# A change to a kernel

A Trainium2 kernel in raw Bass. Each change is traced through the code before it is run; then its result is given, and at the end why.

## The inputs

From the reference program:

~~~python
kernel_name = 'mk_xattn_seq_d2_seqx_r8_09b8d9'
~~~

The reference program's inputs, by name, type and shape:

~~~text
x: float32 [16, 128, 256]
ctx_2048: float32 [16, 128, 256]
L0_xattn_Wq: float32 [128, 128]
L0_xattn_Wk: float32 [128, 128]
L0_xattn_Wv: float32 [128, 128]
L0_xattn_Wo: float32 [128, 128]
L0_xattn_ln_q_g: float32 [128]
L0_xattn_ln_q_b: float32 [128]
L0_xattn_ln_kv_g: float32 [128]
L0_xattn_ln_kv_b: float32 [128]
L0_xattn_ffn_ln_g: float32 [128]
L0_xattn_ffn_ln_b: float32 [128]
L0_xattn_W1: float32 [128, 256]
L0_xattn_b1: float32 [256]
L0_xattn_W2: float32 [256, 128]
L0_xattn_b2: float32 [128]
L1_xattn_ln1_w: float32 [256]
L1_xattn_ln1_b: float32 [256]
L1_xattn_ln2_w: float32 [256]
L1_xattn_ln2_b: float32 [256]
L1_xattn_maa_x: float32 [256]
L1_xattn_maa_w1: float32 [256, 160]
L1_xattn_maa_w2: float32 [5, 32, 256]
L1_xattn_maa_stack: float32 [1, 5, 256]
L1_xattn_time_decay: float32 [256]
L1_xattn_td_w1: float32 [256, 64]
L1_xattn_td_w2: float32 [64, 256]
L1_xattn_u: float32 [32, 8, 1]
L1_xattn_Wr: float32 [256, 256]
L1_xattn_Wk: float32 [256, 256]
L1_xattn_Wv: float32 [256, 256]
L1_xattn_Wg: float32 [256, 256]
L1_xattn_Wo: float32 [256, 256]
L1_xattn_gn_w: float32 [256]
L1_xattn_gn_b: float32 [256]
L1_xattn_ffn_maa_k: float32 [256]
L1_xattn_ffn_maa_r: float32 [256]
L1_xattn_Wfk: float32 [256, 256]
L1_xattn_Wfr: float32 [256, 256]
L1_xattn_Wfv: float32 [256, 256]
~~~

## The kernel

This version passes the check below. Parts that the changes do not touch are left out, as marked.

~~~python
import math
import struct
import numpy as np
import concourse.bass as bass
from concourse import mybir
from contextlib import ExitStack
from dataclasses import dataclass
F32 = mybir.dt.float32
BF16 = mybir.dt.bfloat16
ACT = mybir.ActivationFunctionType
ALU = mybir.AluOpType
AX_X = mybir.AxisListType.X
NB, C, T = 16, 128, 256
H0, D0 = 16, 8
NQB = T // 128
EPS = 1e-5
NPART = 3
NTERM = 6
ROWS = D0 * NTERM
NTILE = H0 // 2
MROWS = 2
EROWS = ROWS + MROWS
UNITS = 16
PV_LAG = 2
NPROB = 8
LAG = 12
FILL = 3
RAW_AT = LAG + 8 + PV_LAG - UNITS
SLOTS = 4
BF16_ONES = struct.unpack("<f", struct.pack("<I", 0x3F803F80))[0]
class Turn:
    def __init__(self, n):
        self.n = n
        self.slot = n % SLOTS
        self.use = n // SLOTS
def need(engine, sem, value):
    if isinstance(value, int) and value <= 0:
        return
    engine.wait_ge(sem, value)
def attention(nc, env):
# ... lines 41 to 54 left out
    KS = [sb(f"KS{s}", [128, NTILE, T], BF16) for s in range(SLOTS)]
    QS = [sb(f"QS{s}", [128, NTILE, T], BF16) for s in range(SLOTS)]
    VA = [sb(f"VA{s}", [128, NQB, H0, 32], F32) for s in range(SLOTS)]
# ... lines 58 to 63 left out
    SM, SC, VB = pb[0:2], pb[2:4], pb[4:6]
# ... lines 65 to 68 left out
    NCONST = env["nconst"]
# ... lines 70 to 86 left out
    STACK_OUT, STACK_IN, M_IN, RAW_OUT = 6 * 16, 4 * 16, 2 * 16, 16
    def plan(v):
        def turn(off):
            return Turn(v + off) if 0 <= v + off < NB else None
        return {"v": v, "y": turn(4), "x": turn(3), "a": turn(2), "l": turn(1), "b": turn(0), "h": turn(-1), "t": turn(-2)}
    def stream(p, s):
        return (p["t"], s + UNITS - LAG) if s < LAG else (p["h"], s - LAG)
    def iterations(engine, run):
        for v in range(-3, NB + 2):
            run(plan(v))
    def unit(u):
        return u // 8, (u % 8) // 2, u % 2
    def cunit(u):
        return (u % 4) // 2, u // 4, 1 - u % 2
# ... lines 101 to 174 left out
        def load_x(x):
            need(act, pos_added, x.n - 1)
            act.dma_start(xin[x.slot][:, :, :, :], W["x_ctx"][bass.ds(x.n, 1), :, :, :, :].rearrange("o t w b c -> (o t) w b c")).then_inc(x_in[x.slot], 16)
# ... lines 178 to 279 left out
        def deviation(x):
            pool.wait_ge(aggr_done, x.n + 1)
            need(pool, normed, x.n)
            nc.gpsimd.tensor_tensor(rstd[:, :], mv[:, :, 1], epst[:, 0:4], ALU.add).then_inc(var_done, 1)
            pool.wait_ge(var_done, x.n + 1)
            nc.gpsimd.tensor_tensor(rstd[:, :], rstd[:, :], half[:, 0:4], ALU.pow).then_inc(rstd_ready, 1)
# ... lines 286 to 310 left out
    def stored(engine, batches):
        for k in range(SLOTS):
            engine.wait_ge(raw_out[k], batches // SLOTS * RAW_OUT)
            engine.wait_ge(q_kept[k], batches // SLOTS * 16)
    def tables(sp):
        sp.dma_start(pe_tab[:, :, :], W["pos"]).then_inc(pos_in, 16)
        sp.dma_start(ident[:, :], W["ident"]).then_inc(consts_in, 16)
        for dst, src in ((wq, "L0_xattn_Wq"), (wk, "L0_xattn_Wk"), (wv, "L0_xattn_Wv")):
            sp.dma_start(dst[:, :], W[src]).then_inc(consts_in, 16)
        sp.dma_start(lnc[:, :], W["ln"]).then_inc(consts_in, 16)
# ... lines 321 to 358 left out
    def clear(dve):
        for k in range(SLOTS // 2):
            nc.vector.memset(KS[k][:, :, :].rearrange("p t q -> p (t q)").bitcast(F32), BF16_ONES).then_inc(stack_set, 1)
    def clear_rest(dve):
        for k in range(SLOTS // 2, SLOTS):
            nc.vector.memset(KS[k][:, :, :].rearrange("p t q -> p (t q)").bitcast(F32), BF16_ONES).then_inc(stack_set, 1)
        for k in range(SLOTS):
            dve.wait_ge(va_zero, k + 1)
            nc.vector.memset(VA[k][:, :, :, D0:D0 + 1], 1.0).then_inc(va_set, 1)
    return {"tensor": tensor, "scalar": scalar, "vector": vector, "gpsimd": gpsimd, "sync": sync, "clear": clear, "tables": tables, "stored": stored}
FP = 2
NPAIR = NB // FP
F0 = 2 * C // 128
DEN_CHUNKS = ((0, 8), (8, 12), (12, 16))
NDEN = len(DEN_CHUNKS)
EARLY = 2
# ... lines 375 to 395 left out
    def __init__(self, it, c):
        self.n = it * 2 + c
        self.slot = c % 2
        self.use = it + c // 2
def feed_forward(nc, env):
# ... lines 401 to 427 left out
    IN = 6 * 16
    def plan(v):
        def pair(off):
            return Pair(0, v + off) if 0 <= v + off < NPAIR else None
        return pair(1), pair(0), pair(-1), pair(-2)
    def iterations(engine, run, then):
        for v in range(NPAIR + 2):
            run(*plan(v))
            for step in then.get(v, ()):
                step()
    def load_denominators(sp, k):
        b0, b1 = DEN_CHUNKS[k]
        n = 4 * (b1 - b0)
        src = scr["raw"][b0:b1].rearrange("b (j r) g q -> (b j) r g q", j=4)[:, D0, :, :]
        for g in range(4):
            sp.dma_start(den[k][n * g:n * g + n, :], src[:, g, :]).then_inc(den_in, 16)
    def store_reciprocals(sp, k):
        sp.wait_ge(den_done, k + 1)
        b0, b1 = DEN_CHUNKS[k]
        n = 4 * (b1 - b0)
        view = scr["rden"][b0:b1].rearrange("b j d g q -> (b j) d g q")
        for g in range(4):
            sp.dma_start(view[:, :, g, :], den[k][n * g:n * g + n, :].unsqueeze(1).broadcast_to((n, D0, T))).then_inc(den_out, 16)
    DEN = 4 * 16
    def chunk_of(n):
        return [k for k, (b0, b1) in enumerate(DEN_CHUNKS) if b0 <= n * FP < b1][0]
    def load(sp, n):
        a = Pair(0, n)
        raw = scr["raw"][bass.ds(a.n * 2, 2), :, :, :].rearrange("b (j r) g q -> j r g b q", j=4)
        src_r = scr["rden"][bass.ds(a.n * 2, 2)].rearrange("b j d g q -> (j d g) b q")
        src_q = scr["q"][bass.ds(a.n * 2, 2), :, :].rearrange("b c q -> c b q")
        need(sp, f_ctx, a.n - 1)
        need(sp, f_r, a.n - 1)
        for j in range(4):
            sp.dma_start(ctx_t[a.slot][32 * j:32 * j + 32, :, :], raw[j, 0:D0].rearrange("r g b q -> (r g) b q")).then_inc(f_in[a.slot], 16)
        sp.wait_ge(den_out, (chunk_of(n) + 1) * DEN)
        sp.dma_start(rden[a.slot][:, :, :], src_r).then_inc(f_in[a.slot], 16)
        sp.dma_start(q_t[a.slot][:, :, :], src_q).then_inc(f_in[a.slot], 16)
    def sync(sp, group):
        load_denominators(sp, NDEN - 1)
        load(sp, 4)
        load(sp, 5)
        store_reciprocals(sp, NDEN - 1)
        group(0)
        load(sp, 6)
        group(1)
        load(sp, 7)
    def kept(engine, pairs):
        for k in range(2):
            need(engine, f_kept[k], (pairs + 1 - k) // 2 * 16)
    def gpsimd(pool, then):
        def context(a):
            pool.wait_ge(f_in[a.slot], a.use * IN + IN)
            need(pool, f_y, a.n - 1)
            nc.gpsimd.tensor_tensor(cn[a.slot][:, :], ctx_t[a.slot][:, :, :].rearrange("p b q -> p (b q)"),
                                    rden[a.slot][:, :, :].rearrange("p b q -> p (b q)"), ALU.mult).then_inc(f_ctx, 1)
        def run(nxt, a, b, c):
            if nxt and nxt.n >= EARLY + 2:
                context(nxt)
            if a:
                pool.wait_ge(f_aggr, a.n + 1)
                nc.gpsimd.tensor_tensor(rstd[:, :], mv[:, :, 1], epst[:, 0:4], ALU.add).then_inc(f_var, 1)
                pool.wait_ge(f_var, a.n + 1)
                nc.gpsimd.tensor_tensor(rstd[:, :], rstd[:, :], half[:, 0:4], ALU.pow).then_inc(f_rstd, 1)
            if nxt and EARLY <= nxt.n < EARLY + 2:
                context(nxt)
# ... lines 494 to 497 left out
        def projected(n):
            pe.wait_ge(f_ctx, n + 1)
            need(pe, f_r, n)
            nc.tensor.matmul(Y[:, :], wo[:, :], cn[n % 2][:, :], start=True, stop=True).then_inc(f_y, 1)
        def channels(n):
            pe.wait_ge(f_normed, n + 1)
            need(pe, f_h, n)
            for j in range(4):
                last = nc.tensor.transpose(t2[:, j, :], xn[:, j, :], ident[:, :])
            last.then_inc(f_chan, 1)
        def tokens(n):
            need(pe, f_normed, n)
            pe.wait_ge(f_r, n + 1)
            for j in range(4):
                last = nc.tensor.transpose(t1[:, j, :], r[n % 2][:, j * 128:(j + 1) * 128], ident[:, :])
            last.then_inc(f_tok, 1)
        def hidden(n):
            pe.wait_ge(f_h, n + 1)
            need(pe, f_ge, n)
            for f in range(F0):
                last = nc.tensor.matmul(FF[f][:, :], w1[:, f * 128:(f + 1) * 128], hT[n % 2][:, :], start=True, stop=True)
            last.then_inc(f_hid, 1)
# ... lines 520 to 534 left out
        def opening():
            pe.wait_ge(env["weights_in"], env["nweights"])
            projected(0)
# ... lines 538 to 541 left out
        def features(n):
            act.wait_ge(f_chan, n + 1)
            nc.scalar.activation(hT[n % 2][:, :], T2[:, :], ACT.Identity, bias=fvec[:, 1:2], scale=fvec[:, 0:1]).then_inc(f_h, 1)
        def run(nxt, a, b, c):
            if b and b.n >= EARLY - 1:
                features(b.n)
            if b:
                act.wait_ge(f_hid, b.n + 1)
                need(act, f_ff, b.n - 1)
                for f in range(F0):
                    last = nc.scalar.activation(ge[b.slot][:, f, :], FF[f][:, :], ACT.Gelu, bias=fvec[:, 3 + f:4 + f])
                last.then_inc(f_ge, 1)
            if c:
                act.wait_ge(f_out, c.n + 1)
                act.dma_start(scr["x1"][bass.ds(c.n * 2, 2), :, :].rearrange("b c q -> c b q"), o[c.slot][:, :, :]).then_inc(f_kept[c.slot], 16)
        def opening():
            act.wait_ge(env["weights_in"], env["nweights"])
            features(0)
        return {(NB + 1, 1): opening}, lambda then: iterations(act, run, then)
    def invert(dve, k):
        dve.wait_ge(den_in, DEN * k + DEN)
        n = 16 * (DEN_CHUNKS[k][1] - DEN_CHUNKS[k][0])
        nc.vector.reciprocal(den[k][0:n, :], den[k][0:n, :]).then_inc(den_done, 1)
    def vector(dve, then):
        def run(nxt, a, b, c):
            if a:
                dve.wait_ge(f_y, a.n + 1)
                nc.vector.tensor_tensor(r[a.slot][:, :], Y[:, :], q_t[a.slot][:, :, :].rearrange("p b q -> p (b q)"), ALU.add).then_inc(f_r, 1)
                dve.wait_ge(f_tok, a.n + 1)
                for j in range(4):
                    last = nc.vector.bn_stats(stats[:, j, :], t1[:, j, :])
                last.then_inc(f_stats, 1)
                dve.wait_ge(f_stats, a.n + 1)
                need(dve, f_rstd, a.n)
                need(dve, f_normed, a.n)
                nc.vector.tensor_copy(first[:, :], stats[:, 3, 0:1])
                for j in range(4):
                    last = nc.vector.bn_aggr(mv[:, j, :], stats[:, j, :])
                last.then_inc(f_aggr, 1)
            if c:
                dve.wait_ge(f_ff, c.n + 1)
                dve.wait_ge(f_rk, c.n + 1)
                need(dve, f_kept[c.slot], c.use * 16)
                nc.vector.tensor_tensor(o[c.slot][:, :, :].rearrange("p b q -> p (b q)"), O[:, :], rk[c.slot][:, :], ALU.add).then_inc(f_out, 1)
            if a:
                need(dve, f_out, a.n - 1)
                dve.wait_ge(f_r, a.n + 1)
                nc.vector.tensor_scalar(rk[a.slot][:, :], r[a.slot][:, :], fvec[:, 2:3], None, ALU.add).then_inc(f_rk, 1)
                dve.wait_ge(f_rstd, a.n + 1)
                need(dve, f_chan, a.n)
                for j in range(4):
                    last = nc.vector.tensor_scalar(xn[:, j, :], t1[:, j, :], mv[:, j, 0:1], rstd[:, j:j + 1], ALU.subtract, ALU.mult)
                last.then_inc(f_normed, 1)
        iterations(dve, run, {3: [lambda: invert(dve, NDEN - 1)], **then})
    return {"tensor": tensor, "scalar": scalar, "vector": vector, "gpsimd": gpsimd, "sync": sync,
            "load_denominators": load_denominators, "store_reciprocals": store_reciprocals, "load": load, "invert": invert, "kept": kept}
L1, E1, H1, S1 = 128, 256, 32, 8
EB = E1 // 128
GB = 2
NG = NB // GB
NMIX, DM, DD = 5, 32, 64
JH = 4
VECS = ("ln1_w", "ln1_b", "maa_x", "stack0", "stack1", "stack2", "stack3", "stack4", "time_decay", "u", "gn_w", "gn_b",
        "ln2_w", "ln2_b", "ffn_maa_k", "ffn_maa_r")
MIX_K, MIX_W, MIX_V, MIX_R, MIX_G = range(NMIX)
MIX_ORDER = (MIX_W, MIX_K, MIX_V, MIX_R, MIX_G)
def early_tiles(keep):
    N = GB * L1
    x_in = [keep(f"g_xin{i}", [128, GB, E1], F32) for i in range(2)]
    st1 = [keep(f"g_st1_{i}", [128, EB, GB], F32) for i in range(2)]
    xn, sx = keep("g_xn", [128, GB, E1], F32), [keep(f"g_sx{i}", [128, EB, N], F32) for i in range(2)]
    xa = [keep(f"g_xa_{i}", [128, EB, GB, L1 + 1], F32) for i in range(2)]
    th5, th5b = keep("g_th5", [128, N], F32), keep("g_th5b", [DM, N], F32)
    norms = [(keep(f"g_stats{i}", [128, GB, 6], F32), keep(f"g_mv{i}", [128, GB, 2], F32), keep(f"g_rstd{i}", [128, GB], F32), keep(f"g_off{i}", [128, GB], F32)) for i in range(2)]
    return x_in, st1, xn, sx, xa, th5, th5b, norms
def recurrent(nc, env):
    sb, pb, sem, W, scr = env["sb"], env["pb"], env["sem"], env["in"], env["dram"]
    ident, half, epst = env["ident"], env["half"], env["epst"]
    w, vec, hvec = env["g_w"], env["g_vec"], env["g_hvec"]
    maa1, maa2, maa2b, td1, td2 = env["g_maa1"], env["g_maa2"], env["g_maa2b"], env["g_td1"], env["g_td2"]
    maa1x, headsum_u = env["g_maa1x"], env["g_headsum_u"]
    headsum, centre, headmean, hsel = env["g_headsum"], env["g_centre"], env["g_headmean"], env["g_hsel"]
    N = GB * L1
    def v(name, eb):
        return vec[:, eb, VECS.index(name):VECS.index(name) + 1]
    def t3(name):
        return sb(name, [128, EB, N], F32)
    def two(name):
        return [t3(f"{name}{i}") for i in range(2)]
    def bl(ap):
        return ap.rearrange("p (b l) -> p b l", b=GB)
    def cols(tile):
        return tile[:, :, :].rearrange("p a n -> p (a n)")
    x_in, st1, xn, sx, xa, th5, th5b, norms = env["early_tiles"]
    NZ = 4
    z = [sb(f"g_z{i}", [128, N], F32) for i in range(NZ)]
    xm = [two(f"g_xm{f}_") if f == MIX_G else [t3(f"g_xm{f}")] * 2 for f in range(NMIX)]
    tdh = sb("g_tdh", [DD, N], F32)
    ew = t3("g_ew")
    kT, vT, rT = two("g_k"), two("g_v"), two("g_r")
    s0 = [sb(f"g_s0_{i}", [128, EB, S1, GB], F32) for i in range(2)]
    UN = [(hb, jq) for jq in range(S1 // JH) for hb in range(EB)]
    NU = len(UN)
    vbc = [sb(f"g_vbc{i}", [128, JH, N], F32) for i in range(NU)]
    aS = [sb(f"g_a{i}", [128, JH, N], F32) for i in range(2)]
    SS = [sb(f"g_S{i}", [128, JH, N], F32) for i in range(2)]
    gth, ruk = t3("g_gth"), t3("g_ruk")
    gs, og = two("g_gs"), two("g_og")
    xres = [sb(f"g_xres{i}", [128, GB, E1], F32) for i in range(2)]
    st0 = [sb(f"g_st0_{i}", [128, EB, GB], F32) for i in range(2)]
    cent, sq, on, gated = t3("g_cent"), t3("g_sq"), t3("g_on"), t3("g_gated")
    sd, rg = sb("g_sd", [GB * H1, L1], F32), sb("g_rg", [GB * H1, L1], F32)
    x1 = sb("g_x1", [128, GB, E1], F32)
    xn2, xa2, sx2 = sb("g_xn2", [128, GB, E1], F32), sb("g_xa2", [128, EB, GB, L1 + 1], F32), t3("g_sx2t")
    xk, xr, kk = t3("g_xk"), t3("g_xr"), t3("g_kk")
    th2, y = sb("g_th2", [128, GB, E1], F32), sb("g_y", [128, GB, E1], F32)
    out_t = [sb(f"g_out{i}", [128, GB, E1], F32) for i in range(2)]
    def pair(bank):
        return bank[:, :].rearrange("p (a n) -> p a n", a=EB)
    DECAY, MIX, PROJ_A, PROJ_B, STATE, T6, T7 = pb[0], pb[1:3], pb[3], pb[4], pb[5], pb[6], pb[7]
    def opens(g, n):
        return isinstance(g, Pair) and isinstance(g.n, int) and g.n == n
    def early(g):
        return opens(g, 0) or opens(g, 1)
    def feat(g):
        return STATE if early(g) else PROJ_A
    usual = Output(cent, sq, on, gated, sd, rg, x1, xn2, xa2, sx2, xk, xr, kk, th2, y, T6, T7, 1)
    final = Output(xm[0][0], xm[1][0], xm[2][0], xm[3][0], z[0][0:GB * H1, 0:L1], z[1][0:GB * H1, 0:L1], ew, xn, xa[0], sx[0],
                   kT[0], vT[0], rT[0], x_in[0], x_in[1], MIX[0], MIX[1], 0)
    def stage(g):
        return final if isinstance(g.n, int) and g.n == NG - 1 else usual
    def spare(engine, done, count, g):
        if stage(g) is usual:
            need(engine, s[done], count)
    def spread_banks(o):
        return o.bank6[:, 0:L1], o.bank7[:, N:N + L1]
    NM = NMIX * EB
    def mix_bank(g, i):
        return pair(MIX[((g.slot * NM + i) // EB) % 2])[:, i % EB, :]
    def mix_buffer(g, i):
        return z[(g.slot * NM + i) % NZ][:, :]
    decay_set = sem("g_decay_set")
    x_ready, res_ready, s0_ready = ([sem(f"g_{k}{i}") for i in range(2)] for k in ("x_ready", "res_ready", "s0_ready"))
    g_out = [sem(f"g_out{i}") for i in range(2)]
    g_vin = [sem(f"g_vin{i}") for i in range(NU)]
    names = ("stats aggr var rstd off normed feat xa edge sx maa th5 xxx z xm proj evac projg gth gsd ewd kv edge2 scan rs summed ruk cb "
             "cv og cent sq var2 sd vg rb on on2 gated wo x1 "
             "stats2 aggr2 var3 rstd2 off2 normed2 feat2 xc edgec sx2 xk kkp kkr kk rrp th2 fvp y fin").split()
    s = {n: sem("g_" + n) for n in names}
    PJ = 5
    J_HID, J_K, J_DECAY, J_V, J_R = range(PJ)
    OPENING = {J_HID: 0, J_V: 1, J_K: 2, J_DECAY: 3, J_R: 4}
    def through(g, *steps):
        place = OPENING if opens(g, 0) else {j: j for j in range(PJ)}
        return g.n * PJ + max(place[j] for j in steps) + 1
    def plan(it, c, static):
        def group(off):
            return Pair(it, c + off) if not static or 0 <= c + off < NG else None
        return group(2), group(1) if not (static and c == -1) else None, group(0), group(-1), group(-2), group(-3)
    def iterations(engine, run, stop=NG):
        for c in range(-1, 4):
            run(*plan(0, c, True))
        with engine.Fori(2, NG // 2 - 1) as it:
            for c in (0, 1):
                run(*plan(it, c, False))
        for c in range(NG - 2, stop):
            run(*plan(0, c, True))
    first, second = Pair(0, 0), Pair(0, 1)
    LAST, AHEAD, BEFORE = Pair(0, NG - 1), Pair(0, NG - 2), Pair(0, NG - 3)
    def spread_values(engine, f, i, jl):
        hb, jq = UN[i]
        src = vT[f.slot][H1 * jl + 16 * hb:H1 * jl + 16 * hb + 16, jq, :]
        engine.dma_start(vbc[i][:, jl, :], src.unsqueeze(1).broadcast_to((16, S1, N))).then_inc(g_vin[i], 16)
    def sync(sp, kept):
        def x_rows(g):
            return scr["x1"][bass.ds(g.n * GB, GB), :, :].rearrange("b l e -> l b e")
        def small(name, g):
            return W[name][bass.ds(g.n, 1), :, :].rearrange("o p x -> (o p) x")
        def load_front(g):
            src, src_st = x_rows(g), small("st1", g)
            need(sp, s["edge"], g.n - 1)
            need(sp, s["normed"], g.n - 1)
            sp.dma_start(x_in[g.slot][:, :, :], src).then_inc(x_ready[g.slot], 16)
            sp.dma_start(st1[g.slot][:, :, :].rearrange("p a b -> p (a b)"), src_st).then_inc(x_ready[g.slot], 16)
        def run(x, e, f, m, t, u):
            if m:
                src, src_st = x_rows(m), small("st0", m)
                need(sp, s["edgec"], m.n - 1)
                need(sp, s["x1"], m.n - 1)
                sp.dma_start(xres[m.slot][:, :, :], src).then_inc(res_ready[m.slot], 16)
                sp.dma_start(st0[m.slot][:, :, :].rearrange("p a b -> p (a b)"), src_st).then_inc(res_ready[m.slot], 16)
            if x and not opens(x, 1):
                load_front(x)
            if u:
                dst = W["out"][bass.ds(u.n * GB, GB), :, :].rearrange("b l e -> l b e")
                sp.wait_ge(s["fin"], u.n + 1)
                sp.dma_start(dst, out_t[u.slot][:, :, :]).then_inc(g_out[u.slot], 16)
            if f:
                src = small("s0", f)
                need(sp, s["edge2"], f.n * NU - NU)
                sp.dma_start(s0[f.slot][:, :, :, :].rearrange("p a j b -> p (a j b)"), src).then_inc(s0_ready[f.slot], 16)
                sp.wait_ge(s["evac"], through(f, J_V))
                for i in range(NU):
                    need(sp, s["kv"], f.n * NU - NU + i + 1)
                    for jl in range(0, JH, 2 if opens(f, 0) and i == 0 else 1):
                        spread_values(sp, f, i, jl)
        def ahead(n):
            kept(sp, n + 1)
            load_front(Pair(0, n))
        def everything():
            kept(sp, NPAIR)
            iterations(sp, run, NG + 3)
            for i in range(2):
                sp.wait_ge(g_out[i], NG // 2 * 16)
        return ahead, everything
    def gpsimd(pool):
        def rsqrt(n, i, aggr, var, done):
            _, mv, rstd, _ = norms[i]
            pool.wait_ge(s[aggr], n + 1)
            need(pool, s["normed2" if done == "rstd2" else "normed"], n)
            nc.gpsimd.tensor_tensor(rstd[:, :], mv[:, :, 1], epst[:, 0:GB], ALU.add).then_inc(s[var], 1)
            pool.wait_ge(s[var], n + 1)
            nc.gpsimd.tensor_tensor(rstd[:, :], rstd[:, :], half[:, 0:GB], ALU.pow).then_inc(s[done], 1)
        def scale(e):
            rsqrt(e.n, 0, "aggr", "var", "rstd")
        def key_value(i, m):
            hb = UN[i][0]
            if i == 0:
                pool.wait_ge(s0_ready[m.slot], m.use * 16 + 16)
                pool.wait_ge(s["evac"], through(m, J_K))
            pool.wait_ge(g_vin[i], (m.n + 1) * 16 * JH)
            need(pool, s["scan"], m.n * NU + i - 1)
            key = bl(kT[m.slot][:, hb, :])[:, :, 0:L1 - 1].unsqueeze(1).broadcast_to((128, JH, GB, L1 - 1))
            a4 = aS[i % 2][:, :, :].rearrange("p j (b l) -> p j b l", b=GB)
            v4 = vbc[i][:, :, :].rearrange("p j (b l) -> p j b l", b=GB)
            nc.gpsimd.tensor_copy(a4[:, :, :, 0], s0[m.slot][:, hb, UN[i][1] * JH:(UN[i][1] + 1) * JH, :]).then_inc(s["edge2"], 1)
            nc.gpsimd.tensor_tensor(a4[:, :, :, 1:L1], v4[:, :, :, 0:L1 - 1], key, ALU.mult).then_inc(s["kv"], 1)
        def gate(t):
            o = stage(t)
            pool.wait_ge(s["on2"], t.n + 1)
            pool.wait_ge(s["gsd"], t.n * EB + EB)
            spare(pool, "wo", t.n, t)
            nc.gpsimd.tensor_tensor(cols(o.gated), cols(o.on), cols(gs[t.slot]), ALU.mult).then_inc(s["gated"], 1)
        def deviation(t):
            rsqrt(t.n, stage(t).norm, "aggr2", "var3", "rstd2")
        def output(t):
            o = stage(t)
            need(pool, g_out[t.slot], t.use * 16)
            pool.wait_ge(s["y"], t.n + 1)
            nc.gpsimd.tensor_tensor(cols(out_t[t.slot]), cols(o.y), cols(o.x1), ALU.add).then_inc(s["fin"], 1)
        def run(x, e, f, m, t, u):
            def mixed(i0, i1):
                if not f:
                    return
                for i in range(i0, i1):
                    mix, eb = MIX_ORDER[i // EB], i % EB
                    pool.wait_ge(s["z"], f.n * NM + i + 1)
                    nc.gpsimd.tensor_tensor(bl(xm[mix][f.slot][:, eb, :]), bl(mix_buffer(f, i)), xa[f.slot][:, eb, :, 1:L1 + 1], ALU.add).then_inc(s["xm"], 1)
            def keys_for_bonus():
                pool.wait_ge(s["evac"], through(f, J_R))
                nc.gpsimd.tensor_tensor(cols(ruk), cols(rT[f.slot]), cols(kT[f.slot]), ALU.mult).then_inc(s["ruk"], 1)
            if opens(f, 0):
                mixed(0, 10)
                key_value(0, f)
                scale(x)
                return
            if m and not opens(m, 0):
                key_value(2, m)
            if f:
                need(pool, s["proj"], f.n * PJ)
                need(pool, s["projg"], f.n - 1)
            mixed(0, 4)
            if opens(m, 0):
                key_value(1, m)
            if u:
                output(u)
            mixed(4, 6)
            if opens(m, 0):
                key_value(2, m)
            if t:
                gate(t)
            if m and not opens(m, 0):
                key_value(3, m)
            if t:
                deviation(t)
            mixed(6, 8)
            if opens(m, 0):
                key_value(3, m)
            if f:
                need(pool, s["cb"], f.n)
                keys_for_bonus()
                key_value(0, f)
            mixed(8, 10)
            if x and not opens(x, 1):
                scale(x)
            if f:
                key_value(1, f)
        def everything():
            iterations(pool, run)
            key_value(2, LAST)
            output(BEFORE)
            key_value(3, LAST)
            gate(AHEAD)
            deviation(AHEAD)
            gate(LAST)
            deviation(LAST)
            output(AHEAD)
            output(LAST)
        return {4: [lambda: scale(first)], 5: [lambda: scale(second)]}, everything
    def tensor(pe):
        def to_features(src, bank, ready, n, done):
            pe.wait_ge(s[ready], n + 1)
            for eb in range(EB):
                for b in range(GB):
                    last = nc.tensor.transpose(bank[:, eb * N + b * L1:eb * N + (b + 1) * L1], src[:, b, eb * 128:(eb + 1) * 128], ident[:, :])
            last.then_inc(s[done], 1)
        def idle_products(bank, n):
            for _ in range(n):
                nc.tensor.matmul(bank[:, 0:E1], ident[:, :], w["Wk"][:, 0, :], start=True, stop=True)
        def features(e, f=None):
            if f:
                pe.wait_ge(s["evac"], through(f, J_K))
            to_features(xn, feat(e), "normed", e.n, "feat")
        def mixing(e, f=None):
            if f:
                pe.wait_ge(s["evac"], through(f, J_R))
            pe.wait_ge(s["xa"], e.n + 1)
            for eb in range(EB):
                nc.tensor.matmul(bl(feat(e)[:, 0:N]), maa1[:, eb, 0:128], xa[e.slot][:, eb, :, 1:L1 + 1], start=(eb == 0), stop=False)
            pe.wait_ge(s["sx"], e.n + 1)
            for eb in range(EB):
                nc.tensor.matmul(feat(e)[:, 0:N], maa1x[:, eb, 0:128], sx[e.slot][:, eb, :], start=False, stop=(eb == EB - 1))
        def last_mixing(e):
            for eb in range(EB):
                for b in range(GB):
                    nc.tensor.matmul(feat(e)[DM * b:DM * b + DM, N:N + L1], maa1[:, eb, 128:160], xa[e.slot][:, eb, b, 1:L1 + 1], start=(eb == 0), stop=False)
            for eb in range(EB):
                for b in range(GB):
                    last = nc.tensor.matmul(feat(e)[DM * b:DM * b + DM, N:N + L1], maa1x[:, eb, 128:160], sx[e.slot][:, eb, b * L1:(b + 1) * L1],
                                            start=False, stop=(eb == EB - 1))
            last.then_inc(s["maa"], 1)
        def project(g, mix, wt, bank, done):
            pe.wait_ge(s["xm"], g.n * NM + (MIX_ORDER.index(mix) + 1) * EB)
            for ob in range(EB):
                for eb in range(EB):
                    last = nc.tensor.matmul(pair(bank)[:, ob, :], wt[:, eb, ob * 128:(ob + 1) * 128], xm[mix][g.slot][:, eb, :],
                                            start=(eb == 0), stop=(eb == EB - 1))
            last.then_inc(s[done], 1)
        def sums(m, i):
            hb, jq = UN[i]
            if i == 0:
                pe.wait_ge(s["cv"], m.n + 1)
            pe.wait_ge(s["rs"], m.n * NU + i + 1)
            for j in range(JH):
                last = nc.tensor.matmul(pair(STATE)[H1 * j:H1 * j + H1, jq, :], headsum[:, hb, 0:H1], SS[i % 2][:, j, :],
                                        start=(hb == 0), stop=(hb == EB - 1))
            last.then_inc(s["summed"], 1)
        def to_positions(src, wt, bank, done):
            for b in range(GB):
                for eb in range(EB):
                    last = nc.tensor.matmul(bank[:, b * E1:(b + 1) * E1], src[:, eb, b * L1:(b + 1) * L1], wt[:, eb, :],
                                            start=(eb == 0), stop=(eb == EB - 1))
            last.then_inc(s[done], 1)
        def centred(t):
            o = stage(t)
            pe.wait_ge(s["og"], t.n + 1)
            spare(pe, "th2", t.n, t)
            for jq in range(EB):
                for k in range(EB):
                    last = nc.tensor.matmul(pair(o.bank6)[:, jq, :], centre[:, (k != jq) * 1, :], og[t.slot][:, k, :], start=(k == 0), stop=(k == EB - 1))
            last.then_inc(s["cent"], 1)
        def variance(t):
            o = stage(t)
            pe.wait_ge(s["sq"], t.n + 1)
            spare(pe, "y", t.n, t)
            for jq in range(EB):
                for b in range(GB):
                    last = nc.tensor.matmul(o.bank7[H1 * b:H1 * b + H1, 0:L1], headmean[:, :], o.sq[:, jq, b * L1:(b + 1) * L1],
                                            start=(jq == 0), stop=(jq == EB - 1))
            last.then_inc(s["var2"], 1)
        def bonus(m):
            pe.wait_ge(s["ruk"], m.n + 1)
            need(pe, s["og"], m.n)
            for hb in range(EB):
                last = nc.tensor.matmul(pair(STATE)[:, 0, :], headsum_u[:, hb, :], ruk[:, hb, :], start=(hb == 0), stop=(hb == EB - 1))
            last.then_inc(s["cb"], 1)
        def gates(m):
            pe.wait_ge(s["evac"], through(m, J_V, J_DECAY))
            project(m, MIX_G, w["Wg"], PROJ_B, "projg")
        def spread(t):
            o = stage(t)
            pe.wait_ge(s["vg"], t.n + 1)
            for b in range(GB):
                r = slice(H1 * b, H1 * b + H1)
                last = nc.tensor.matmul(spread_banks(o)[b], hsel[r, :], o.rg[r, :], start=True, stop=True)
            last.then_inc(s["rb"], 1)
        def projected(t):
            o = stage(t)
            pe.wait_ge(s["gated"], t.n + 1)
            to_positions(o.gated, w["Wo"], o.bank7, "wo")
        def output_features(t):
            o = stage(t)
            to_features(o.xn2, o.bank6, "normed2", t.n, "feat2")
        def keys(t):
            o = stage(t)
            pe.wait_ge(s["xk"], t.n * 2 + 1)
            for ob in range(EB):
                for eb in range(EB):
                    last = nc.tensor.matmul(pair(o.bank7)[:, ob, :], w["Wfk"][:, eb, ob * 128:(ob + 1) * 128], o.xk[:, eb, :],
                                            start=(eb == 0), stop=(eb == EB - 1))
            last.then_inc(s["kkp"], 1)
        def receptance(t):
            o = stage(t)
            pe.wait_ge(s["xk"], t.n * 2 + 2)
            to_positions(o.xr, w["Wfr"], o.bank6, "rrp")
        def values(t):
            o = stage(t)
            pe.wait_ge(s["kk"], t.n + 1)
            to_positions(o.kk, w["Wfv"], o.bank7, "fvp")
        def run(x, e, f, m, t, u):
            def mixes(pair_of):
                i0 = MIX_ORDER.index(pair_of[0]) * EB
                need(pe, s["z"], f.n * NM + i0 + (len(pair_of) - 2) * EB)
                for eb in range(EB):
                    for k, mix in enumerate(pair_of):
                        out = mix_bank(f, i0 + k * EB + eb)
                        if mix == MIX_G:
                            last = nc.tensor.matmul(out, maa2b[:, eb * 128:(eb + 1) * 128], th5b[:, :], start=True, stop=True)
                        else:
                            r = slice(DM * mix, DM * mix + DM)
                            last = nc.tensor.matmul(out, maa2[r, eb * 128:(eb + 1) * 128], th5[r, :], start=True, stop=True, tile_position=(DM * mix, 0))
                last.then_inc(s["xxx"], len(pair_of))
# ... lines 974 to 1081 left out
        def second_features():
            pe.wait_ge(s["xa"], 1)
            features(second)
        def first_mixing():
            pe.wait_ge(s["xa"], 2)
            mixing(first)
            last_mixing(first)
        return {6: [lambda: features(first)], 7: [second_features], NPAIR: [first_mixing]}, everything
    def scalar(act):
        def normalise(n, i, src, dst, ready, done):
            _, _, rstd, off = norms[i]
            act.wait_ge(s[ready], n + 1)
            for b in range(GB):
                last = nc.scalar.activation(dst[:, b, :], src[:, b, :], ACT.Identity, bias=off[:, b:b + 1], scale=rstd[:, b:b + 1])
            last.then_inc(s[done], 1)
        def first_norm(e):
            need(act, s["feat"], e.n)
            normalise(e.n, 0, x_in[e.slot], xn, "off", "normed")
        def affine(e):
            need(act, s["sx"], e.n - 1)
            need(act, s["maa"], e.n - 1)
            need(act, s["xm"], e.n * NM - NM)
            act.wait_ge(x_ready[e.slot], e.use * 32 + 32)
            nc.scalar.activation(xa[e.slot][:, :, :, 0], st1[e.slot][:, :, :], ACT.Copy).then_inc(s["edge"], 1)
            act.wait_ge(s["feat"], e.n + 1)
            for eb in range(EB):
                last = nc.scalar.activation(xa[e.slot][:, eb, :, 1:L1 + 1], bl(pair(feat(e))[:, eb, :]), ACT.Identity, bias=v("ln1_b", eb), scale=v("ln1_w", eb))
            last.then_inc(s["xa"], 1)
        def mixing_tanh(e):
            need(act, s["xxx"], e.n * NMIX)
            act.wait_ge(s["maa"], e.n + 1)
            for b in range(GB):
                nc.scalar.activation(th5b[:, b * L1:(b + 1) * L1], feat(e)[DM * b:DM * b + DM, N:N + L1], ACT.Tanh)
            nc.scalar.activation(th5[:, :], feat(e)[:, 0:N], ACT.Tanh).then_inc(s["th5"], 1)
        def squares(t):
            o = stage(t)
            act.wait_ge(s["cent"], t.n + 1)
            spare(act, "var2", t.n, t)
            nc.scalar.activation(cols(o.sq), o.bank6[:, :], ACT.Square)
            spare(act, "on", t.n, t)
            nc.scalar.activation(cols(o.cent), o.bank6[:, :], ACT.Copy).then_inc(s["sq"], 1)
        def deviations(t):
            o = stage(t)
            spare(act, "vg", t.n, t)
            act.wait_ge(s["var2"], t.n + 1)
            nc.scalar.activation(o.sd[:, :], o.bank7[0:GB * H1, 0:L1], ACT.Sqrt, bias=epst[0:GB * H1, 0:1]).then_inc(s["sd"], 1)
        def gate_tanh(m):
            need(act, s["gsd"], m.n * EB)
            act.wait_ge(s["projg"], m.n + 1)
            nc.scalar.activation(cols(gth), PROJ_B[:, :], ACT.Tanh, scale=0.5).then_inc(s["gth"], 1)
        def scaled(t):
            o = stage(t)
            act.wait_ge(s["on"], t.n + 1)
            for hb in range(EB):
                last = nc.scalar.activation(o.on[:, hb, :], o.on[:, hb, :], ACT.Identity, bias=hvec[:, hb, 1:2], scale=hvec[:, hb, 0:1])
            last.then_inc(s["on2"], 1)
        def output_norm(t):
            o = stage(t)
            spare(act, "feat2", t.n, t)
            normalise(t.n, o.norm, o.x1, o.xn2, "off2", "normed2")
        def output_affine(t):
            o = stage(t)
            spare(act, "xk", t.n * 2, t)
            act.wait_ge(res_ready[t.slot], t.use * 32 + 32)
            nc.scalar.activation(o.xa2[:, :, :, 0], st0[t.slot][:, :, :], ACT.Copy).then_inc(s["edgec"], 1)
            act.wait_ge(s["feat2"], t.n + 1)
            for eb in range(EB):
                last = nc.scalar.activation(o.xa2[:, eb, :, 1:L1 + 1], bl(pair(o.bank6)[:, eb, :]), ACT.Identity, bias=v("ln2_b", eb), scale=v("ln2_w", eb))
            last.then_inc(s["xc"], 1)
        def squared_keys(t):
            o = stage(t)
            spare(act, "fvp", t.n, t)
            act.wait_ge(s["kkp"], t.n + 1)
            nc.scalar.activation(cols(o.kk), o.bank7[:, :], ACT.Relu).then_inc(s["kkr"], 1)
            act.wait_ge(s["kkr"], t.n + 1)
            nc.scalar.activation(cols(o.kk), cols(o.kk), ACT.Square).then_inc(s["kk"], 1)
        def receptance_tanh(t):
            o = stage(t)
            spare(act, "y", t.n, t)
            act.wait_ge(s["rrp"], t.n + 1)
            nc.scalar.activation(cols(o.th2), o.bank6[:, :], ACT.Tanh, scale=0.5).then_inc(s["th2"], 1)
        def run(x, e, f, m, t, u):
            def ready(j):
                act.wait_ge(s["proj"], through(f, j))
# ... lines 1166 to 1177 left out
            def values():
                need(act, s["kv"], f.n * NU - NU)
                need(act, s["cv"], f.n - 1)
                ready(J_V)
                nc.scalar.activation(cols(vT[f.slot]), PROJ_B[:, :], ACT.Copy).then_inc(s["evac"], 1)
# ... lines 1183 to 1246 left out
        def statistics(n, i, src, st_, ag):
            stats, mv = norms[i][:2]
            for b in range(GB):
                last = nc.vector.bn_stats(stats[:, b, :], src[:, b, :])
            last.then_inc(s[st_], 1)
            dve.wait_ge(s[st_], n + 1)
            need(dve, s["off2" if ag == "aggr2" else "off"], n)
            for b in range(GB):
                last = nc.vector.bn_aggr(mv[:, b, :], stats[:, b, :])
            last.then_inc(s[ag], 1)
        def offset(n, i, ready, done):
            _, mv, rstd, off = norms[i]
            dve.wait_ge(s[ready], n + 1)
            nc.vector.scalar_tensor_tensor(off[:, :], mv[:, :, 0], -1.0, rstd[:, :], ALU.mult, ALU.mult).then_inc(s[done], 1)
        def first_statistics(e):
            dve.wait_ge(x_ready[e.slot], e.use * 32 + 32)
            statistics(e.n, 0, x_in[e.slot], "stats", "aggr")
        def first_norm(e):
            need(dve, s["normed"], e.n)
            offset(e.n, 0, "rstd", "off")
        def shift(n, src, dst, ready, edge, done):
            dve.wait_ge(s[ready], n + 1)
            dve.wait_ge(s[edge], n + 1)
            nc.vector.tensor_tensor(dst[:, :, :].rearrange("p a (b l) -> p a b l", b=GB), src[:, :, :, 0:L1], src[:, :, :, 1:L1 + 1],
                                    ALU.subtract).then_inc(s[done], 1)
        def mixing_input(e):
            need(dve, s["maa"], e.n)
            need(dve, s["z"], e.n * NM - NM)
            shift(e.n, xa[e.slot], sx[e.slot], "xa", "edge", "sx")
        def scan(m, i):
            hb, jq = UN[i]
            if i == 0:
                dve.wait_ge(s["ewd"], m.n + 1)
            dve.wait_ge(s["kv"], m.n * NU + i + 1)
            need(dve, s["summed"], m.n * NU + i - 1)
            for j in range(JH):
                last = nc.vector.tensor_tensor_scan(SS[i % 2][:, j, :], pair(DECAY)[:, hb, :], aS[i % 2][:, j, :], 0.0, ALU.mult, ALU.add)
            last.then_inc(s["scan"], 1)
        def received(m, i):
            hb = UN[i][0]
            dve.wait_ge(s["scan"], m.n * NU + i + 1)
            nc.vector.tensor_tensor(SS[i % 2][:, :, :], SS[i % 2][:, :, :], rT[m.slot][:, hb:hb + 1, :].broadcast_to((128, JH, N)), ALU.mult).then_inc(s["rs"], 1)
        def bonus(m):
            need(dve, s["cent"], m.n - 1)
            dve.wait_ge(s["cb"], m.n + 1)
            nc.vector.tensor_tensor(og[m.slot][:, :, :], STATE[:, 0:N].unsqueeze(1).broadcast_to((128, EB, N)), vT[m.slot][:, :, :], ALU.mult).then_inc(s["cv"], 1)
        def inverse(t):
            o = stage(t)
            spare(dve, "rb", t.n, t)
            dve.wait_ge(s["sd"], t.n + 1)
            nc.vector.reciprocal(o.rg[:, :], o.sd[:, :]).then_inc(s["vg"], 1)
        def normalised(t):
            o = stage(t)
            spare(dve, "gated", t.n, t)
            dve.wait_ge(s["sq"], t.n + 1)
            dve.wait_ge(s["rb"], t.n + 1)
            for b in range(GB):
                l = slice(b * L1, (b + 1) * L1)
                last = nc.vector.tensor_tensor(o.on[:, :, l], o.cent[:, :, l], spread_banks(o)[b].unsqueeze(1).broadcast_to((128, EB, L1)), ALU.mult)
            last.then_inc(s["on"], 1)
        def gates(m):
            need(dve, s["gated"], m.n - 1)
            dve.wait_ge(s["gth"], m.n + 1)
            nc.vector.scalar_tensor_tensor(cols(gs[m.slot]), cols(gth), 1.0, PROJ_B[:, :], ALU.add, ALU.mult).then_inc(s["gsd"], EB)
        def residual(t):
            o = stage(t)
            dve.wait_ge(res_ready[t.slot], t.use * 32 + 32)
            dve.wait_ge(s["wo"], t.n + 1)
            spare(dve, "fin", t.n, t)
            nc.vector.tensor_tensor(cols(o.x1), o.bank7[:, :], cols(xres[t.slot]), ALU.add).then_inc(s["x1"], 1)
        def statistics_of(t):
            o = stage(t)
            dve.wait_ge(s["x1"], t.n + 1)
            statistics(t.n, o.norm, o.x1, "stats2", "aggr2")
        def output_offset(t):
            need(dve, s["normed2"], t.n)
            offset(t.n, stage(t).norm, "rstd2", "off2")
        def shifted(t):
            o = stage(t)
            spare(dve, "rrp", t.n, t)
            spare(dve, "xk", t.n * 2, t)
            shift(t.n, o.xa2, o.sx2, "xc", "edgec", "sx2")
            dve.wait_ge(s["sx2"], t.n + 1)
            for dst, name in ((o.xk, "ffn_maa_k"), (o.xr, "ffn_maa_r")):
                for eb in range(EB):
                    last = nc.vector.scalar_tensor_tensor(bl(dst[:, eb, :]), bl(o.sx2[:, eb, :]), v(name, eb), o.xa2[:, eb, :, 1:L1 + 1], ALU.mult, ALU.add)
                last.then_inc(s["xk"], 1)
        def summed(m):
            dve.wait_ge(s["summed"], m.n * NU + NU)
            nc.vector.tensor_tensor(cols(og[m.slot]), STATE[:, :], cols(og[m.slot]), ALU.add).then_inc(s["og"], 1)
        def output(t):
            o = stage(t)
            dve.wait_ge(s["th2"], t.n + 1)
            dve.wait_ge(s["fvp"], t.n + 1)
            spare(dve, "fin", t.n, t)
            nc.vector.scalar_tensor_tensor(cols(o.y), cols(o.th2), 1.0, o.bank7[:, :], ALU.add, ALU.mult).then_inc(s["y"], 1)
        def run(x, e, f, m, t, u):
            def mix(i0, i1):
                if not f:
                    return
                for i in range(i0, i1):
                    kind, eb = MIX_ORDER[i // EB], i % EB
                    need(dve, s["xm"], f.n * NM + i - NZ + 1)
                    if eb == 0:
                        dve.wait_ge(s["xxx"], f.n * NMIX + i // EB + 1)
                    nc.vector.scalar_tensor_tensor(mix_buffer(f, i), mix_bank(f, i), v(f"stack{kind}", eb), sx[f.slot][:, eb, :], ALU.add, ALU.mult).then_inc(s["z"], 1)
# ... lines 1353 to 1435 left out
def program(nc, W):
    persistent = ExitStack()
    with persistent:
        sem = lambda name: persistent.enter_context(nc.semaphore(name))
        sb = lambda name, shape, dt: persistent.enter_context(nc.sbuf_tensor(name, shape, dt))
        env = {"sem": sem, "in": W, "sb": sb}
        env["pb"] = [persistent.enter_context(nc.psum_tensor(f"bank{i}", [128, 512], F32)) for i in range(8)]
        env["dram"] = {
            "stack": nc.dram_tensor("stack_scratch", [SLOTS, 2, 128, NTERM, T], BF16).ap(),
            "q": nc.dram_tensor("q_scratch", [NB, C, T], F32).ap(),
            "raw": nc.dram_tensor("raw_scratch", [NB, 128, 4, T], F32).ap(),
            "rden": nc.dram_tensor("rden_scratch", [NB, 4, D0, 4, T], F32).ap(),
            "x1": nc.dram_tensor("x1_scratch", [NB, C, T], F32).ap(),
# ... lines 1449 to 1472 left out
        for phase in (attention, feed_forward, recurrent):
            with ExitStack() as arena:
                env["sb"] = lambda name, shape, dt: arena.enter_context(nc.sbuf_tensor(name, shape, dt))
# ... lines 1476 to 1483 left out
            def denominators(k):
                phases[0]["stored"](sp, DEN_CHUNKS[k][1])
                ffn["load_denominators"](sp, k)
            def opening_pairs():
                ffn["load"](sp, 0)
                ffn["load"](sp, 1)
            def reciprocals_and_pair():
                ffn["store_reciprocals"](sp, 1)
                ffn["load"](sp, 2)
# ... lines 1493 to 1498 left out
        def _(pool):
            nc.gpsimd.memset(half[:, :], -0.5).then_inc(const_set, 1)
            nc.gpsimd.memset(epst[:, :], EPS).then_inc(const_set, 1)
            nc.gpsimd.memset(zero[:, :, :], 0.0).then_inc(const_set, 1)
            pool.wait_ge(const_set, 3)
            phases[0]["gpsimd"](pool)
            first_group, rest = phases[2]["gpsimd"](pool)
            phases[1]["gpsimd"](pool, first_group)
            rest()
        @block.tensor
        def _(pe):
            pe.wait_ge(consts_in, env["nconst"])
            guests, pairs = phases[1]["tensor"](pe)
            phases[0]["tensor"](pe, guests)
            pe.wait_ge(derived_set, 2)
            first_group, rest = phases[2]["tensor"](pe)
            pairs(first_group)
            rest()
        @block.scalar
        def _(act):
            guests, pairs = phases[1]["scalar"](act)
            phases[0]["scalar"](act, guests)
            act.wait_ge(derived_set, 1)
            first_group, rest = phases[2]["scalar"](act)
            pairs(first_group)
            rest()
# ... lines 1525 to 1541 left out
MATS = ("Wk", "Wv", "Wr", "Wg", "Wo", "Wfk", "Wfr", "Wfv")
# ... lines 1543 to 1560 left out
    def halves(m):
        return np.ascontiguousarray(m.reshape(EB, 128, -1).transpose(1, 0, 2))
# ... lines 1563 to 1585 left out
def kernel(**inputs):
    import concourse.bacc as bacc
    from concourse.bass_utils import run_bass_kernel_spmd
    nc = bacc.Bacc("TRN2", target_bir_lowering=False, num_devices=1)
    arrays = {"in_" + k: v for k, v in arrays_for(inputs).items()}
    W = {k[3:]: nc.dram_tensor(k, v.shape, mybir.dt.from_np(v.dtype), kind="ExternalInput").ap() for k, v in arrays.items()}
    W["out"] = nc.dram_tensor("result", (NB, L1, E1), F32, kind="ExternalOutput").ap()
    program(nc, W)
    r = run_bass_kernel_spmd(nc, [arrays], core_ids=[0])
    return r.results[0]["result"]
~~~

## The check

Each version is built for the chip and then run in the instruction-level simulator with its race detector on. The run must end, and the outputs must be finite and agree with the reference within bounds. A version can fail by a data race, a semaphore race, a deadlock, NaN or inf, wrong values, a read of memory that it has not written, or a refusal by the build. The simulator fills memory that was never written with NaN and refuses most reads of bytes that still belong to an earlier tile.

## Change 1, to the kernel above

~~~diff
--- before.py
+++ after.py
@@ -743,6 +743,8 @@
                 sp.wait_ge(s["evac"], through(f, J_V))
                 for i in range(NU):
                     need(sp, s["kv"], f.n * NU - NU + i + 1)
+                    if opens(f, 0) and i == 1:
+                        sp.wait_ge(g_vin[0], 3 * 16)
                     for jl in range(0, JH, 2 if opens(f, 0) and i == 0 else 1):
                         spread_values(sp, f, i, jl)
         def ahead(n):
~~~

### Trace

1. The diff has one hunk, in `run` of the recurrent phase's `sync`. Before the `spread_values` loop it adds `sp.wait_ge(g_vin[0], 3 * 16)` when `opens(f, 0) and i == 1`. It touches the semaphore `g_vin[0]` and its threshold of 48. No buffer, PSUM bank, shape, index or increment changes.

2. When does the branch run? `opens(g, n)` needs a `Pair` with integer `n` equal to 0. The static part of `iterations` gives `f = group(0)` with `n = 0` at c = 0. At c = -1, `group(0)` is None because `0 <= c + off` fails. In the `Fori` part and in later static trips `g.n` has other numbers. UN has 8/4 * 2 = 4 entries, so i runs 0..3 and i == 1 occurs once. The wait is issued exactly once.

3. Which increments has the sync queue made on `g_vin[0]` by then? For group 0 and i = 0 the loop is `range(0, JH, 2 if opens(f, 0) and i == 0 else 1)`, which is jl = 0, 2. Each `spread_values` ends with `.then_inc(g_vin[i], 16)`, so this queue supplies 32. At i = 1 the step is 1 and the increments go to `g_vin[1]`. Sync alone never reaches 48 before the new wait.

4. Is 48 reachable at all? The consumer, `key_value(0, f)` for group 0, has `pool.wait_ge(g_vin[i], (m.n + 1) * 16 * JH)`, which is 64. The kernel before the change passes, so two further transfers, jl = 1 and 3, must come from another queue. Their issuing lines are in omitted parts (`scalar`'s `run` is partly left out), so their exact place is not asserted. The total for group 0 is four transfers of 16, or 64, and 48 lies below it.

5. Could the wait hang? That would need the other queue's jl = 1 or 3 to depend on something sync issues after i = 1 of group 0. Those transfers read `vT[0]` rows, ready once V is evacuated, and write `vbc[0][:, 1, :]` and `vbc[0][:, 3, :]`. The reader of `vbc[0]` is `key_value(0, f)`, which waits only for `g_vin[0]`, `s0_ready[0]`, K's evacuation and `scan`. `s0` is loaded earlier in the same sync trip, before the spreads. No printed line makes the partner transfers depend on `g_vin[1]` or later, so a cycle is not shown.

6. Which increments can meet 48? Four transfers, two from sync and two from another queue, may be in flight on one semaphore. Nothing printed orders jl = 0 and jl = 2 against each other, nor either against the partner pair. The Trainium skill's page "DMA: Bandwidth & Descriptors" says that a transfer's 16 counts come from up to 16 engines finishing independently, that completion is not FIFO per issuing engine, and that with several DMAs on one semaphore an intermediate value does not tell which bytes have landed. So 48 can be met by jl {0, 1, 2}, {0, 1, 3}, {0, 2, 3} or {1, 2, 3}, or by pieces of all four. The threshold is met by different increments from one schedule to another.

7. Do the older waits have that shape? For group 0, pool waits for 64, all four transfers, so any order of completion gives the same meaning. For group 1 the wait is 128. Group 1's i = 0 spreads on sync follow `need(sp, s["kv"], f.n * NU - NU + i + 1)` = kv >= 1, and that increment comes after pool has seen 64. So group 1's increments cannot mix into group 0's count. The new wait is the only printed one on `g_vin` below a complete set.

8. Does the wait alter any data ordering? After it, sync writes `vbc[1]` from `vT[0]`. Neither depends on `vbc[0]`, and `wait_ge(s["evac"], through(f, J_V))` already covers the source. Nothing loses an ordering, no memory access is added or moved, and the values would be unchanged. The remaining trips, e.g. group 3 or 7, issue the same instructions as before.

9. Weighing: the data stays ordered and a hang is not supported by printed lines. The fault is the partial-count wait of 48 against four unordered transfers from two queues totalling 64, a condition present on every schedule and met when group 0 reaches i == 1. A detector that asks whether different increments can satisfy a wait should report it. The remaining doubt is whether it reports a wait that protects no bytes, and where the unseen queue issues its pair. The forecast is a semaphore race.

Verdict before the run: it fails with a semaphore race (chance of passing: 14 in 100).

### Result

The version failed with a semaphore race.

~~~text
SemaphoreRace: SP (I-549) waits for semaphore $190 g_vin0 >= 48, which can be met by SP (I-546) (incremented it to 16), Activation (I-6550) (incremented it to 32), SP (I-547) (incremented it to 48) and also by Activation (I-6550) (incremented it to 32), SP (I-547) (incremented it to 48), Activation (I-6551) (incremented it to 64): on hardware the wait may pass after either.
~~~

## Trying a fix

Step 6 found it: SP (I-549) waits for g_vin0 >= 48, while SP (I-546, I-547) and Activation (I-6550, I-6551) supply 64 unordered. The repair must count the complete set of JH transfers; no other printed g_vin wait has this slip.

~~~diff
--- before.py
+++ after.py
@@ -745,5 +745,5 @@
                     need(sp, s["kv"], f.n * NU - NU + i + 1)
                     if opens(f, 0) and i == 1:
-                        sp.wait_ge(g_vin[0], 3 * 16)
+                        sp.wait_ge(g_vin[0], JH * 16)
                     for jl in range(0, JH, 2 if opens(f, 0) and i == 0 else 1):
                         spread_values(sp, f, i, jl)
~~~

At 64 every one of the four group-0 transfers is needed, so no other selection meets the wait. Group 1's increments from SP follow this wait in its own program order. The new risk is a deadlock if Activation (I-6551) depends on later SP work. The message numbers it directly after I-6550, and pool already needs 64 before its first key-value product, so a cycle is unlikely. Chance of passing: 93 in 100.

The patched version passed the check.

The run confirms that the build accepts the wait at 64, with no race and no deadlock, though the version was not run on a chip. The patch cures the fault, since only the full set of four transfers meets the threshold. It gives up one overlap: SP now holds the group-0 spreads into `vbc[1]` until the last transfer into `vbc[0]` has landed. The try says that the repair must count the complete set. Taking the added wait out would also remove the race, since the wait guards no bytes and the kernel without it passes. No other printed place needs mending.

## Why change 1 failed

The rule is the check's: different increments must not be able to satisfy one wait. Its ground is the DMA page of the Trainium skill, cited in step 6. Before the change only pool waited on this semaphore in the printed lines, and for a complete set. On a chip the wait could pass at different moments, but it guards no bytes, so by the printed code the results would be unharmed (not run).

The trace in hindsight. Step 6 decided it, on the counts of steps 3 and 4. One item of step 5 is false: `key_value(0, f)` is said to wait for `scan` as well. For group 0 and i = 0 that threshold is 0 * 4 + 0 - 1 = -1, and `need` returns without a wait. Nothing rested on it.

Step 4 inferred the partner queue from the total, its issuing lines being left out; the message confirms two Activation increments. Step 9 doubted that a wait which protects no bytes would be reported; it was. The patched version waits for all four transfers and ends without a hang in the simulator, which supports step 5's finding that no cycle is shown.

To carry over. When a wait is added on a semaphore that several DMAs share, from one queue or from more, add up every increment of that round and compare the threshold with the total. A smaller value that several subsets can reach is a semaphore race, even where the wait guards no data, unless each increment left out is ordered after the wait or after the increments that it counts.
